# A change to a kernel

A Trainium2 kernel in raw Bass. Each change is traced through the code before it is run; then its result is given, and at the end why.

## The inputs

From the reference program:

~~~python
kernel_name = 'mk_seq_preln_d1_jaxref_r8_bb5e73'
~~~

The reference program's inputs, by name, type and shape:

~~~text
L0_attn_x: float32 [4, 1024, 128]
L0_attn_Wp: float32 [128, 128]
L0_attn_bp: float32 [128]
L0_attn_Wq: float32 [128, 128]
L0_attn_bq: float32 [128]
L0_attn_Wk: float32 [128, 128]
L0_attn_bk: float32 [128]
L0_attn_Wv: float32 [128, 128]
L0_attn_bv: float32 [128]
L0_attn_Wo: float32 [128, 128]
L0_attn_bo: float32 [128]
L0_ffn_shared_w1: float32 [512, 128]
L0_ffn_shared_b1: float32 [512]
L0_ffn_shared_w2: float32 [128, 512]
L0_ffn_shared_b2: float32 [128]
L0_ffn_router_w: float32 [8, 128]
L0_ffn_router_b: float32 [8]
L0_ffn_spec_w1: float32 [8, 512, 128]
L0_ffn_spec_b1: float32 [8, 512]
L0_ffn_spec_w2: float32 [8, 128, 512]
L0_ffn_spec_b2: float32 [8, 128]
~~~

## The kernel

This version passes the check below. Parts that the changes do not touch are left out, as marked.

~~~python
import concourse.bass as bass
from concourse import mybir
from contextlib import ExitStack
P = 128
BATCHES, SEQ, D = 4, 1024, 128
TOKENS = BATCHES * SEQ
HEADS = 16
HEAD_DIM = D // HEADS
NEIGH = 3
FF = 512
FC = FF // P
EXPERTS = 8
EPS = 1e-5
TB = SEQ // P
TILES = TOKENS // P
GROUPS = P // HEADS
GT = SEQ // GROUPS
SLOT = 512
SJ = SLOT // P
REGION = TOKENS + SLOT
PAD_ROW = EXPERTS * REGION
XG_ROWS = PAD_ROW + SLOT
ROW = D + 2
SLOT_TILES = 2 * TOKENS // SLOT + EXPERTS - 1
PAD_TOKEN = 4 * TOKENS
SH_TILES = TOKENS // SLOT
def preln_local_attention_moe(nc, x, attn_w, bo, sw1_t, sb1, sw2_t, sb2, rb,
# ... lines 28 to 30 left out
    ALU = mybir.AluOpType
    ACT = mybir.ActivationFunctionType
    X = mybir.AxisListType.X
    SCALE = float(HEAD_DIM) ** -0.5
    xg = nc.dram_tensor("rows_by_expert", (XG_ROWS, ROW), fp32, kind="Internal").ap()
    yg = nc.dram_tensor("expert_outputs", (2 * TOKENS, D), fp32, kind="Internal").ap()
    with ExitStack() as ctx:
        def sb(name, shape, dt=fp32):
            return ctx.enter_context(nc.sbuf_tensor(name, shape, dt))
        def sem(name):
            return ctx.enter_context(nc.semaphore(name))
        bank = [ctx.enter_context(nc.psum_tensor(f"bank{i}", [P, 512], fp32)) for i in range(8)]
        ident = sb("ident", [P, P])
        score_mask = sb("score_mask", [P, 2 * P - HEADS])
        expand = sb("expand", [P, GROUPS, P], fp32r)
        before = sb("before", [P, P], bf16)
# ... lines 47 to 55 left out
        def part_of(n):
            at[0] += n
            return attn_sb[:, at[0] - n:at[0]]
# ... lines 59 to 77 left out
        sb2_sb = sb("sb2_sb", [P, 1])
        raw = [sb(f"raw{i}", [P, FF]) for i in range(2)]
        sw = sb("sw", [P, 4, FF], fp32r)
        h_hi = sb("h_hi", [P, FC, SLOT], fp32r)
# ... lines 82 to 85 left out
        ARENA = 2 * SEQ + NEIGH * 512 + 3 * (SEQ + 2) + NEIGH * SEQ
        arena = sb("arena", [P, ARENA])
        at = [0]
        def piece(n):
            at[0] += n
            assert at[0] <= ARENA
            return arena[:, at[0] - n:at[0]]
# ... lines 93 to 105 left out
        yt = [piece(SLOT) for _ in range(2)]
# ... lines 107 to 152 left out
        TIN, DOWN, TOUT = 4, 5, 6
        SH_OUT = 7
# ... lines 155 to 158 left out
        W_LOADS = 16 * 3
# ... lines 160 to 189 left out
        t2_ready = sem("t2_ready")
        xt_hi_done, xt_lo_done = sem("xt_hi_done"), sem("xt_lo_done")
# ... lines 192 to 196 left out
        routed = sem("routed")
# ... lines 198 to 225 left out
        sh, ex = Phase("sh"), Phase("ex")
        block = ctx.enter_context(nc.Block())
        def chain(eng, signal):
            n = [0]
            def link(ins):
                n[0] += 1
                ins.then_inc(signal, 1)
                eng.wait_ge(signal, n[0])
            return link
        def wait(eng, signal, value):
            if not isinstance(value, int) or value > 0:
                eng.wait_ge(signal, value)
        def steady(eng, first, last, step):
            assert first % 2 == 0 and (last - first) % 2 == 1
            with eng.Fori(0, (last - first + 1) // 2) as pair:
                for par in range(2):
                    step(eng, pair * 2 + (first + par), par, pair + first // 2)
        def pipeline(eng, tiles, ahead, behind, step, done=0):
            first, last = behind + behind % 2, tiles - 1 - ahead
            if (last - first) % 2 == 0:
                last -= 1
            for i in range(done - ahead, first):
                step(eng, i, i % 2, i // 2)
            steady(eng, first, last, step)
            for i in range(last + 1, tiles + behind):
                step(eng, i, i % 2, i // 2)
        def runs(i, back, tiles):
            return not isinstance(i, int) or 0 <= i - back < tiles
        ACT_HIGH = (1, 3)
        WEIGHT_PIECES = 2 * (EXPERTS + 1)
        POOL_PRODUCTS = 1
        DVE_PIECES = (4, 4)
        PIECES_AT = [4, 6] + [0] * BATCHES
        HALF_GROUPS = GROUPS // 2
        LAST = GROUPS * (BATCHES - 1)
        def neighbours_of(buf, first, n):
            at = buf[:, first:first + n]
            return bass.AP(tensor=at.tensor, offset=at.offset, ap=[list(at.ap[0]), [1, NEIGH], [1, n]])
        def spread_at(use):
            return bank[3 + use % 2] if use < LAST else bank[(3, 4, 0, 1)[(use - LAST) % 4]]
        def weighted_at(c, half):
            return weighted if c < BATCHES - 1 or half == 0 else prod_as_weighted
        def shared_tiles(b):
            return range((b - 2) * SEQ // SLOT, (b - 1) * SEQ // SLOT) if b >= 2 else ()
        SH_FIRST_LEFT = (BATCHES - 2) * SEQ // SLOT
        SH_ROOMY = SH_FIRST_LEFT + 1
        def sh_bank(i, c):
            return bank[c % 2] if i < SH_ROOMY else bank[(0, 1, 3, 4)[c]]
        def sh_hidden(i, c):
            return raw[c % 2][:, :] if i < SH_ROOMY else h_sb[:, c, :]
        def sh_yt(i):
            return raw[0][:, :] if i < SH_ROOMY else yt[i % 2]
        def sh_chunk_before(i, c):
            return FC * i + c - (1 if i < SH_ROOMY else c if i == SH_ROOMY else 3)
        def raw_piece(n):
            if n < 2:
                src, dst = (sw1_t, sw2_t)[n], sw
                e = None
            else:
                e = (n - 2) // 2
                src, dst = (ew1_t, ew2_t)[n % 2][e], w_all[:, e]
            dst = sw[:, :, :] if e is None else w_all[:, e, :, :]
            return src, dst[:, 2 * (n % 2), :], dst[:, 2 * (n % 2) + 1, :]
# ... lines 289 to 323 left out
            def load_rows(sp, i, par, half):
                k = i + 2
                if runs(i, -2, SLOT_TILES):
                    wait(sp, ex.tin, k - 1)
                    wait(sp, ex.idx, k - 1)
                    row = sp.value_load(slot_row[0:1, bass.ds(k, 1)], min_val=0, max_val=PAD_ROW)
                    sp.dma_start(xs[par], xg[bass.ds(row, SLOT), :].rearrange("(j p) c -> p j c", p=P))\
                        .then_inc(ex.rows_in[par], 16)
            def load_tile(sp, i, par, half):
                load_weights(sp, i, par, half, 0)
                load_rows(sp, i, par, half)
                load_weights(sp, i, par, half, 1)
# ... lines 336 to 353 left out
        def _(pool):
# ... lines 355 to 361 left out
            def add_bo(b):
                pool.wait_ge(norm1, b + 1)
                pool.wait_ge(w_in, W_LOADS)
                xb = x_all[:, b * TB:(b + 1) * TB, :]
                g.tensor_tensor(xb, xb, bo_bc[:, :].unsqueeze(1).to_broadcast([P, TB, D]), ALU.add)\
                    .then_inc(bo_added, 1)
            def split_weights(n):
                _, hi, lo = raw_piece(n)
                pool.wait_ge(raw_in[n % 2], 16 * (n // 2 + 1))
                pool.wait_ge(raw_lo, n)
                g.tensor_tensor(hi, raw[n % 2][:, :], one[:, :].to_broadcast([P, FF]), ALU.mult).then_inc(raw_hi, 1)
                pool.wait_ge(raw_hi, n + 1)
                g.tensor_tensor(lo, raw[n % 2][:, :], hi.bitcast(fp32), ALU.subtract).then_inc(raw_lo, 1)
            def scale1(b):
                cols = slice(b * TB, (b + 1) * TB)
                pool.wait_ge(stat1, b + 1)
                link(g.tensor_scalar_add(rstd[:, cols], mv[:, cols, 1], EPS))
                g.tensor_tensor(rstd[:, cols], rstd[:, cols], half_neg[:, cols], ALU.pow).then_inc(pow1, 1)
            def products(b):
                pool.wait_ge(proj_out, 8 * b + 6)
                pool.wait_ge(halo_k, b + 1)
                pool.wait_ge(scores, b)
                g.tensor_tensor(prod, q_sb.unsqueeze(1).to_broadcast([P, NEIGH, SEQ]), neighbours_of(k_sb, 0, SEQ),
                                ALU.mult).then_inc(prod_done, 1)
# ... lines 386 to 405 left out
            link(g.tensor_copy(base[:, :], region_start[:, :]))
            link(g.iota(slot_no[:, :], pattern=[[1, SLOT_TILES]], base=0, channel_multiplier=0,
                        allow_small_or_imprecise_dtypes=True))
            g.memset(ends[:, :, :], 0.0).then_inc(const_ready, 1)
            for b in range(1, BATCHES):
                scale1(b)
            pieces = iter(range(sum(DVE_PIECES), WEIGHT_PIECES))
            for b in range(BATCHES + 2):
                if b < BATCHES:
                    add_bo(b)
                if POOL_PRODUCTS <= b < BATCHES:
                    products(b)
                for _ in range(PIECES_AT[b]):
                    split_weights(next(pieces))
                if b >= 2:
# ... lines 421 to 425 left out
                    pool.wait_ge(norm2, c + 1)
                    pool.wait_ge(routed, c + 1)
                    if c == BATCHES - 1:
                        link(g.memset(pad_rows, 0.0))
# ... lines 430 to 438 left out
            def put_tile(pool, i, par, half):
                k = i - 2
                if runs(i, 2, SLOT_TILES):
                    wait(pool, ex.y_out[par], (half - 1) * 16 * SJ)
                    pool.wait_ge(ex.idx, k + 1)
                    g.tensor_copy(y_row[par][:, :], y_rows[:, bass.ds(k * SJ, SJ)]).then_inc(ex.row, 1)
                    pool.wait_ge(ex.row, k + 1)
                    pool.wait_ge(ex.y, k + 1)
# ... lines 447 to 459 left out
        def _(act):
# ... lines 461 to 467 left out
            def transposed2(act, a, c):
                if 0 <= c < BATCHES:
                    for j in range(2):
                        act.wait_ge(t2_ready, 2 * c + j + 1)
                        a.activation(xt_hi[:, c * SEQ + j * 512:c * SEQ + (j + 1) * 512], bank[5 + j][:, :],
                                     ACT.Copy).then_inc(xt_hi_done, 1)
            def probs_high(act, a, c):
                if 0 <= c < BATCHES:
                    act.wait_ge(probs, c + 1)
                    wait(act, spread, GROUPS * c)
                    a.activation(p_hi[:, :, :], soft[:, :, :], ACT.Copy).then_inc(probs_hi, 1)
            def norm(b, src_tile, r, sh, dst, done):
                for t in range(TB):
                    last = a.activation(dst[:, t, 0:D], x_all[:, b * TB + t, :], ACT.Identity,
                                        bias=sh[:, src_tile + t:src_tile + t + 1],
                                        scale=r[:, src_tile + t:src_tile + t + 1])
                last.then_inc(done, 1)
            def norm1_batch(b):
                wait(act, proj_ready, 8 * (b - 1) + 2 if b else 0)
                act.wait_ge(shift1_done, b + 1)
                norm(b, b * TB, rstd, shift, xn, norm1)
            def load_function(function):
                col = warm_uses[0]
                warm_uses[0] += 1
                a.activation(warm[:, col:col + 1], mv[:, 0, 0:1], function)
            warm_uses = [0]
            def shared_gelu(i):
                for c in range(FC):
                    n = FC * i + c
                    act.wait_ge(sh.up, n + 1)
                    if i != SH_ROOMY:
                        wait(act, sh.h_lo, sh_chunk_before(i, c))
                    if c == 0 and i < SH_ROOMY:
                        act.wait_ge(raw_lo, WEIGHT_PIECES)
                        wait(act, sh.tout, i)
                    bias = sb1_sb[:, c:c + 1]
                    a.activation(sh_hidden(i, c), sh_bank(i, c)[:, :], ACT.Gelu_apprx_tanh, bias=bias)
                    wait(act, sh.down, n - FC + 1)
                    a.activation(h_hi[:, c, :], sh_bank(i, c)[:, :], ACT.Gelu_apprx_tanh, bias=bias)\
                        .then_inc(sh.gelu, 1)
            def shared_out(i):
                act.wait_ge(sh.down, FC * (i + 1))
                wait(act, sh.tout, i - 1)
                a.activation(sh_yt(i), bank[SH_OUT][:, :], ACT.Identity, bias=sb2_sb[:, 0:1]).then_inc(sh.yt, 1)
            norm1_batch(0)
            act.wait_ge(comb_ready, 1)
            a.activation(wcomb[:, :], bank[0][:, 0:3 * D], ACT.Copy).then_inc(comb_w, 1)
            def evacuate(b, j):
                act.wait_ge(proj_ready, 8 * b + j + 1)
                which = j // 2
                dst = (xnt, q_sb, k_sb[:, 1:], v_sb[b % 2][:, 1:])[which][:, (j % 2) * 512:(j % 2 + 1) * 512]
                if which == 0:
                    a.activation(dst, bank[j % 2][:, :], ACT.Copy).then_inc(proj_out, 1)
                else:
                    a.activation(dst, bank[j % 2][:, :], ACT.Identity, bias=bcomb[:, which - 1:which],
                                 scale=SCALE if which == 1 else 1.0).then_inc(proj_out, 1)
            def halo(b, buf, uses, done):
                act.wait_ge(proj_out, 8 * b + uses)
                a.activation(buf[:, 0:1], buf[:, SEQ:SEQ + 1], ACT.Copy)
                a.activation(buf[:, SEQ + 1:SEQ + 2], buf[:, 1:2], ACT.Copy).then_inc(done, 1)
            def exp_scores(c):
                act.wait_ge(shifted, c + 1)
                a.activation(soft[:, :, :], soft[:, :, :], ACT.Exp).then_inc(exps, 1)
# ... lines 531 to 560 left out
                for i in shared_tiles(b)[:1]:
                    shared_out(i)
                for i in shared_tiles(b)[1:]:
                    shared_gelu(i)
                if b >= 2:
                    load_function(ACT.Exp)
            exp_scores(BATCHES - 1)
            transposed2(act, a, BATCHES - 2)
            probs_high(act, a, BATCHES - 1)
            load_function(ACT.Gelu_apprx_tanh)
            for i in range(SH_FIRST_LEFT, SH_TILES):
                shared_out(i - 1)
                shared_gelu(i)
                if i == SH_FIRST_LEFT:
                    transposed2(act, a, BATCHES - 1)
            shared_out(SH_TILES - 1)
            def slot_act(act, i, par, half):
                ph, tiles = ex, SLOT_TILES
                if runs(i, -1, tiles):
                    k = i + 1
                    act.wait_ge(ph.tin, k + 1)
                    wait(act, ph.up, FC * (k - 1))
                    a.activation(xs_hi[1 - par], bank[TIN][:, :], ACT.Copy).then_inc(ph.xs_hi, 1)
                if runs(i, 0, tiles):
                    for c in range(FC):
                        act.wait_ge(ph.up, FC * i + c + 1)
                        wait(act, ph.h_lo, FC * (i - 1) + c + 1)
                        if c in ACT_HIGH:
                            wait(act, ph.down, FC * (i - 1) + c + 1)
                        bias = b_tile[:, bass.ds(i, 1), c:c + 1].rearrange("p a b -> p (a b)")
                        last = a.activation(h_sb[:, c, :], bank[c][:, :], ACT.Gelu_apprx_tanh, bias=bias)
                        if c in ACT_HIGH:
                            last = a.activation(h_hi[:, c, :], bank[c][:, :], ACT.Gelu_apprx_tanh, bias=bias)
                        last.then_inc(ph.gelu, 1)
                if runs(i, 2, tiles):
                    k = i - 2
                    act.wait_ge(ph.tout, k + 1)
                    wait(act, ph.y_out[par], (half - 1) * 16 * SJ)
                    a.activation(y_sb[par], bank[TOUT][:, :].rearrange("p (j d) -> p j d", j=SJ), ACT.Copy)\
                        .then_inc(ph.y, 1)
                if runs(i, 1, tiles):
                    k = i - 1
                    act.wait_ge(ph.down, FC * i)
                    wait(act, ph.tout, k - 1)
                    a.activation(yt[1 - par], bank[DOWN][:, :], ACT.Identity,
                                 bias=b_tile[:, bass.ds(k, 1), FC:FC + 1].rearrange("p a b -> p (a b)")).then_inc(ph.yt, 1)
            slot_act(act, -1, 1, -1)
            act.wait_ge(biases, FC + 1)
# ... lines 609 to 618 left out
        def _(dve):
# ... lines 620 to 630 left out
            def shift1(b):
                cols = slice(b * TB, (b + 1) * TB)
                dve.wait_ge(pow1, b + 1)
                v.scalar_tensor_tensor(shift[:, cols], mv[:, cols, 0], -1.0, rstd[:, cols], ALU.mult, ALU.mult)\
                    .then_inc(shift1_done, 1)
# ... lines 636 to 646 left out
            def softmax_shift(c):
                dve.wait_ge(scores, c + 1)
                wait(dve, probs_lo, c)
                s = scores_at.rearrange("p (n t) -> p n t", n=NEIGH)
                link(v.tensor_reduce(top[:, :], s.rearrange("p n t -> p t n"), X, ALU.max))
                v.tensor_tensor(soft[:, :, :], s, top[:, :].unsqueeze(1).to_broadcast([P, NEIGH, GT]),
                                ALU.subtract).then_inc(shifted, 1)
            def softmax(c):
                dve.wait_ge(exps, c + 1)
                link(v.tensor_reduce(inv[:, :], soft[:, :, :].rearrange("p n t -> p t n"), X, ALU.add))
                link(v.reciprocal(inv[:, :], inv[:, :]))
                v.tensor_tensor(soft[:, :, :], soft[:, :, :], inv[:, :].unsqueeze(1).to_broadcast([P, NEIGH, GT]),
                                ALU.mult).then_inc(probs, 1)
                dve.wait_ge(probs_hi, c + 1)
                v.tensor_tensor(p_lo[:, :, :], soft[:, :, :], p_hi[:, :, :].bitcast(fp32), ALU.subtract)\
                    .then_inc(probs_lo, 1)
            def products(b):
                dve.wait_ge(proj_out, 8 * b + 6)
                dve.wait_ge(halo_k, b + 1)
                wait(dve, scores, b)
                v.tensor_tensor(prod, q_sb.unsqueeze(1).to_broadcast([P, NEIGH, SEQ]), neighbours_of(k_sb, 0, SEQ),
                                ALU.mult).then_inc(prod_done, 1)
            def weigh(c, half):
                dve.wait_ge(halo_v, c + 1)
                for k in range(HALF_GROUPS):
                    use = GROUPS * c + HALF_GROUPS * half + k
                    dve.wait_ge(spread, use + 1)
                    if c < BATCHES - 1 or half == 0:
                        wait(dve, y_ready, 2 * c + half)
                    v.tensor_tensor(weighted_at(c, half)[:, :, k * GT:(k + 1) * GT],
                                    spread_at(use)[:, 0:NEIGH * GT].rearrange("p (n t) -> p n t", n=NEIGH),
                                    neighbours_of(v_sb[c % 2], (HALF_GROUPS * half + k) * GT, GT), ALU.mult)\
                        .then_inc(weighted_v, 1)
            def residual(c, j):
                dve.wait_ge(bo_added, c + 1)
                dve.wait_ge(y_ready, 2 * c + j + 1)
                part = x_all[:, c * TB + 4 * j:c * TB + 4 * j + 4, :]
                v.tensor_tensor(part, bank[5 + j][:, :].rearrange("p (t d) -> p t d", d=D), part, ALU.add)\
                    .then_inc(resid, 1)
                dve.wait_ge(resid, 2 * c + j + 1)
                for t in range(4 * j, 4 * j + 4):
                    last = v.bn_stats(st2[:, t, :], x_all[:, c * TB + t, :])
                if j == 1:
                    link(last)
                    for t in range(TB):
                        last = v.bn_aggr(mv2[:, t, :], st2[:, t, :])
                    link(last)
            def norm2_batch(c):
                link(v.tensor_scalar(rstd2[:, :], mv2[:, :, 1], EPS, None, ALU.add))
                link(v.tensor_scalar(neg_half[:, :], rstd2[:, :], -0.5, None, ALU.mult))
                link(v.tensor_single_scalar(guess[:, :], rstd2[:, :].bitcast(int32), 1, ALU.arith_shift_right))
                link(v.tensor_scalar(rstd2[:, :].bitcast(int32), guess[:, :], -1.0, float(0x5f3759df),
                                     ALU.mult, ALU.add))
                for _ in range(3):
                    link(v.tensor_tensor(square[:, :], rstd2[:, :], rstd2[:, :], ALU.mult))
                    link(v.tensor_tensor(square[:, :], square[:, :], neg_half[:, :], ALU.mult))
                    link(v.scalar_tensor_tensor(rstd2[:, :], square[:, :], 1.5, rstd2[:, :], ALU.add, ALU.mult))
                link(v.scalar_tensor_tensor(shift2[:, :], mv2[:, :, 0], -1.0, rstd2[:, :], ALU.mult, ALU.mult))
                if c >= 2:
                    dve.wait_ge(scattered[c - 2], 16 * 2 * TB)
                    dve.wait_ge(t2_ready, 2 * (c - 1))
                for t in range(TB):
                    last = v.tensor_scalar(rows[c % 2][:, t, 0:D], x_all[:, c * TB + t, :], rstd2[:, t:t + 1],
                                           shift2[:, t:t + 1], ALU.mult, ALU.add)
                last.then_inc(norm2, 1)
                dve.wait_ge(norm2, c + 1)
            def transposed2(c):
                for j in range(2):
                    dve.wait_ge(xt_hi_done, 2 * c + j + 1)
                    cols = slice(c * SEQ + j * 512, c * SEQ + (j + 1) * 512)
                    v.tensor_tensor(xt_lo[:, cols], bank[5 + j][:, :], xt_hi[:, cols].bitcast(fp32), ALU.subtract)\
                        .then_inc(xt_lo_done, 1)
            over = lambda m: m[:, :].unsqueeze(2).to_broadcast([P, TB, EXPERTS])
            by_expert = lambda m: m[:, :].unsqueeze(1).to_broadcast([P, TB, EXPERTS])
            def choose(c):
                dve.wait_ge(logits, c + 1)
                link(v.tensor_tensor(lg[:, :, :], logits_at[:, :, 0, :], by_expert(rb_bc), ALU.add))
                link(v.tensor_tensor(lg[:, :, :], logits_at[:, :, 1, :], lg[:, :, :], ALU.add))
                for best, sel in ((m1, sel1), (m2, sel2)):
                    link(v.tensor_reduce(best[:, :], lg[:, :, :], X, ALU.max))
                    link(v.tensor_tensor(cand[:, :, :], lg[:, :, :], over(best), ALU.is_ge))
                    link(v.tensor_tensor(cand[:, :, :], cand[:, :, :], by_expert(rank_weight), ALU.mult))
                    link(v.tensor_reduce(km[:, :], cand[:, :, :], X, ALU.max))
                    link(v.tensor_tensor(sel[:, :, :], cand[:, :, :], over(km), ALU.is_equal))
                    if sel is sel1:
                        if c >= 2:
                            dve.wait_ge(scattered[c - 2], 16 * 2 * TB)
                        link(v.tensor_scalar(rows[c % 2][:, :, D + 1], km[:, :], -1.0, float(EXPERTS), ALU.mult, ALU.add))
                        link(v.scalar_tensor_tensor(lg[:, :, :], sel1[:, :, :], -3.0e38, lg[:, :, :], ALU.mult, ALU.add))
                v.tensor_tensor(either[:, :, :], sel1[:, :, :], sel2[:, :, :], ALU.add).then_inc(chosen, 1)
                v.tensor_tensor(gap[:, c * TB:(c + 1) * TB], m2[:, :], m1[:, :], ALU.subtract).then_inc(gap_ready, 1)
            def place(c):
                tiles = slice(c * TB, (c + 1) * TB)
                dve.wait_ge(ranks, c + 1)
                link(v.tensor_tensor(slot_at[:, :, :], ranks_at, by_expert(base), ALU.add))
                link(v.tensor_tensor(base[:, :], counts_at, base[:, :], ALU.add))
                link(v.tensor_tensor(sel1[:, :, :], sel1[:, :, :], slot_at[:, :, :], ALU.mult))
                link(v.tensor_tensor(sel2[:, :, :], sel2[:, :, :], slot_at[:, :, :], ALU.mult))
                with nc.allow_low_precision(reason="row numbers are small integers"):
                    link(v.tensor_reduce(pos1[:, tiles], sel1[:, :, :], X, ALU.add))
                    v.tensor_reduce(pos2[:, tiles], sel2[:, :, :], X, ALU.add).then_inc(routed, 1)
                dve.wait_ge(routed, c + 1)
            def shared_split(i, chunks=range(FC)):
                for c in chunks:
                    n = FC * i + c
                    dve.wait_ge(sh.gelu, n + 1)
                    wait(dve, sh.down, n - FC + 1)
                    v.tensor_tensor(h_lo[:, c, :], sh_hidden(i, c), h_hi[:, c, :].bitcast(fp32),
                                    ALU.subtract).then_inc(sh.h_lo, 1)
            def shared_add(i):
                dve.wait_ge(sh.tout, i + 1)
                part = x_all[:, i * SJ:(i + 1) * SJ, :]
                v.tensor_tensor(part, bank[SH_OUT][:, :].rearrange("p (j d) -> p j d", j=SJ), part,
                                ALU.add).then_inc(sh.y, 1)
            def expert_ends():
                v.tensor_copy(pad_at[:, :], base[:, :]).then_inc(ends_known, 1)
            full = [P, SLOT_TILES, EXPERTS]
            def slot_tables():
                link(v.tensor_tensor(n_tiles[:, :], base[:, :], region_start[:, :], ALU.subtract))
                link(v.tensor_scalar(n_int[:, :], n_tiles[:, :], float(SLOT - 1), None, ALU.add))
                link(v.tensor_single_scalar(n_int[:, :], n_int[:, :], SLOT.bit_length() - 1, ALU.arith_shift_right))
                link(v.tensor_copy(n_tiles[:, :], n_int[:, :]))
                link(v.tensor_copy(ends[:, 0, 4:], n_int[:, :]))
                for k in range(3):
                    link(v.tensor_tensor(ends[:, k + 1, 4:], ends[:, k, 4:],
                                         ends[:, k, 4 - (1 << k):4 + EXPERTS - (1 << k)], ALU.add))
                link(v.tensor_tensor(passed, slot_no[:, :].unsqueeze(2).to_broadcast(full),
                                     ends[:, 3, 4:].unsqueeze(1).to_broadcast(full), ALU.is_ge))
                link(v.tensor_reduce(slot_expert[:, :], passed, X, ALU.add))
                link(v.tensor_tensor(passed_n, passed, n_tiles[:, :].unsqueeze(1).to_broadcast(full), ALU.mult))
                link(v.tensor_reduce(n_passed[:, :], passed_n, X, ALU.add))
                link(v.tensor_tensor(n_passed[:, :], slot_no[:, :], n_passed[:, :], ALU.subtract))
                link(v.tensor_scalar(row_of[:, :], slot_expert[:, :], float(REGION), None, ALU.mult))
                link(v.scalar_tensor_tensor(row_f[:, :], n_passed[:, :], float(SLOT), row_of[:, :],
                                            ALU.mult, ALU.add))
                link(v.tensor_scalar(slot_row[:, :], row_f[:, :], float(PAD_ROW), None, ALU.min))
                v.tensor_scalar(slot_w[:, :], slot_expert[:, :], float(EXPERTS - 1), None, ALU.min)\
                    .then_inc(tables, 1)
            def slot_biases():
                dve.wait_ge(bias_in, 16 * 3)
                link(v.tensor_tensor(passed, region_start[:, :].unsqueeze(1).to_broadcast(full),
                                     row_of[:, :].unsqueeze(2).to_broadcast(full), ALU.is_equal))
                for part in range(FC + 1):
                    link(v.tensor_tensor(passed_n, passed, b_all[:, :, part].unsqueeze(1).to_broadcast(full),
                                         ALU.mult))
                    v.tensor_reduce(b_tile[:, :, part], passed_n, X, ALU.add).then_inc(biases, 1)
                    dve.wait_ge(biases, part + 1)
            for b in range(1, BATCHES):
                shift1(b)
            def split_weights(n):
                _, hi, lo = raw_piece(n)
                dve.wait_ge(raw_in[n % 2], 16 * (n // 2 + 1))
                v.tensor_copy(hi, raw[n % 2][:, :]).then_inc(raw_hi, 1)
                dve.wait_ge(raw_hi, n + 1)
                v.tensor_tensor(lo, raw[n % 2][:, :], hi.bitcast(fp32), ALU.subtract).then_inc(raw_lo, 1)
            for b in range(BATCHES):
                if b == 0:
                    for n in range(DVE_PIECES[0]):
                        split_weights(n)
                if b >= 1:
                    softmax_shift(b - 1)
                for i in shared_tiles(b - 1)[1:]:
                    shared_split(i, (2, 3))
                if b >= 1:
                    softmax(b - 1)
                if b < POOL_PRODUCTS:
                    products(b)
                if b == 0:
                    for n in range(DVE_PIECES[0], sum(DVE_PIECES)):
                        split_weights(n)
                if b >= 2:
                    transposed2(b - 2)
                if b >= 1:
                    weigh(b - 1, 0)
                if b >= 2:
                    choose(b - 2)
                for i in shared_tiles(b - 1)[1:]:
                    shared_add(i)
                for i in shared_tiles(b)[:1]:
                    shared_split(i)
                if b >= 2:
                    place(b - 2)
                if b >= 1:
                    weigh(b - 1, 1)
                    residual(b - 1, 0)
                    residual(b - 1, 1)
                for i in shared_tiles(b)[1:]:
                    shared_split(i, (0, 1))
                if b >= 1:
                    norm2_batch(b - 1)
                for i in shared_tiles(b)[:1]:
                    shared_add(i)
            b = BATCHES - 1
            softmax_shift(b)
            shared_split(SH_FIRST_LEFT - 1, (2, 3))
            transposed2(b - 1)
            softmax(b)
            weigh(b, 0)
            weigh(b, 1)
            shared_add(SH_FIRST_LEFT - 1)
            residual(b, 0)
            choose(b - 1)
            residual(b, 1)
            place(b - 1)
            norm2_batch(b)
            shared_split(SH_FIRST_LEFT)
            transposed2(b)
            choose(b)
            shared_add(SH_FIRST_LEFT)
            place(b)
            expert_ends()
            for i in range(SH_FIRST_LEFT + 1, SH_TILES):
                shared_split(i)
                if i == SH_FIRST_LEFT + 1:
                    slot_tables()
                if i > SH_ROOMY:
                    shared_add(i - 1)
            shared_add(SH_TILES - 1)
            slot_biases()
            def slot_dve(dve, i, par, half):
                ph, tiles = ex, SLOT_TILES
                if runs(i, -1, tiles):
                    k, kpar = i + 1, 1 - par
                    dve.wait_ge(ph.rows_in[kpar], (half + par + 1) * 16)
                    v.scalar_tensor_tensor(y_rows[:, bass.ds(k * SJ, SJ)], xs[kpar][:, :, D + 1],
                                           slot_expert[:, bass.ds(k, 1)], xs[kpar][:, :, D],
                                           ALU.is_equal, ALU.add).then_inc(ph.idx, 1)
                    dve.wait_ge(ph.xs_hi, k + 1)
                    v.tensor_tensor(xs_lo[kpar], bank[TIN][:, :], xs_hi[kpar].bitcast(fp32),
                                    ALU.subtract).then_inc(ph.xs_lo, 1)
                if runs(i, 0, tiles):
                    for c in range(FC):
                        dve.wait_ge(ph.gelu, FC * i + c + 1)
                        wait(dve, ph.down, FC * (i - 1) + c + 1)
                        if c not in ACT_HIGH:
                            v.tensor_copy(h_hi[:, c, :], h_sb[:, c, :]).then_inc(ph.h_hi, 1)
                            dve.wait_ge(ph.h_hi, (FC - len(ACT_HIGH)) * i + c // 2 + 1)
                        v.tensor_tensor(h_lo[:, c, :], h_sb[:, c, :], h_hi[:, c, :].bitcast(fp32),
                                        ALU.subtract).then_inc(ph.h_lo, 1)
# ... lines 886 to 899 left out
        def _(pe):
# ... lines 901 to 906 left out
            def project(b, uses):
                for j in uses:
                    use = 8 * b + j
                    wait(pe, proj_out, use - 1)
                    wait(pe, sh.gelu, FC * sum(len(shared_tiles(o)) for o in range(b)) if j < 2 else 0)
                    to = bank[use % 2]
                    if j < 2:
                        if b == 0:
                            pe.wait_ge(comb_w if j == 0 else comb_b, 1)
                        pe.wait_ge(norm1, b + 1)
                        for t in range(4):
                            last = m.transpose(to[:, t * D:(t + 1) * D], xn[:, 4 * j + t, :], ident[:, :])
                    else:
                        if j == 2:
                            pe.wait_ge(comb_w, 1)
                            pe.wait_ge(proj_out, 8 * b + 2)
                        w = (j - 2) // 2
                        last = m.matmul(to[:, :], wcomb[:, w * D:(w + 1) * D], xnt[:, (j % 2) * 512:(j % 2 + 1) * 512],
                                        start=True, stop=True)
                    last.then_inc(proj_ready, 1)
            def score(b):
                pe.wait_ge(prod_done, b + 1)
                wait(pe, shifted, b)
                for grp in range(GROUPS):
                    off = P - HEADS - HEADS * grp
                    last = m.matmul(scores_at, score_mask[:, off:off + P], prod[:, :, grp * GT:(grp + 1) * GT],
                                    start=(grp == 0), stop=(grp == GROUPS - 1))
                last.then_inc(scores, 1)
            def spread_probs(c, half, groups=range(HALF_GROUPS)):
                pe.wait_ge(probs_lo, c + 1)
                for k in groups:
                    use = GROUPS * c + HALF_GROUPS * half + k
                    wait(pe, weighted_v, use - 1 if use < LAST else max(LAST, use - 3))
                    to = spread_at(use)[:, 0:NEIGH * GT]
                    mask = expand[:, HALF_GROUPS * half + k, :]
                    m.matmul(to, mask, p_hi[:, :, :], start=True, stop=False)
                    m.matmul(to, mask, p_lo[:, :, :], start=False, stop=True).then_inc(spread, 1)
            def out_project(c, half):
                pe.wait_ge(weighted_v, (2 * c + half + 1) * HALF_GROUPS)
                wait(pe, xt_lo_done, 2 * (c - 1) + half + 1 if c else 0)
                for t in range(4):
                    for n in range(NEIGH):
                        last = m.matmul(bank[5 + half][:, t * D:(t + 1) * D], weighted_at(c, half)[:, n, t * P:(t + 1) * P],
                                        wo_sb, start=(n == 0), stop=(n == NEIGH - 1))
                last.then_inc(y_ready, 1)
            def transpose2(c):
                pe.wait_ge(norm2, c + 1)
                pe.wait_ge(resid, 2 * (c + 1))
                for j in range(2):
                    for t in range(4):
                        last = m.transpose(bank[5 + j][:, t * D:(t + 1) * D], rows[c % 2][:, 4 * j + t, 0:D], ident[:, :])
                    last.then_inc(t2_ready, 1)
            def router(c):
                pe.wait_ge(xt_lo_done, 2 * (c + 1))
                pe.wait_ge(rw_split, 1)
                wait(pe, routed, c)
                for t in range(TB):
                    cols = slice((c * TB + t) * P, (c * TB + t + 1) * P)
                    to = logits_at[:, t, :, :]
                    m.matmul(to[:, :, :], xt_hi[:, cols], rw_parts[:, :, :], start=True, stop=False)
                    last = m.matmul(to[:, 0, :], xt_lo[:, cols], rw_parts[:, 0, :], start=False, stop=True)
                last.then_inc(logits, 1)
            def rank(c):
                pe.wait_ge(chosen, c + 1)
                to = ranks_at
                m.matmul(to, before[:, :], either[:, :, :], start=True, stop=False, skip_group_check=True)
                for back in range(1, TB):
                    m.matmul(to[:, back:, :], ones_bf[:, :], either[:, 0:TB - back, :], start=False,
                             stop=(back == TB - 1), skip_group_check=True)
                for t in range(TB):
                    last = m.matmul(counts_at, ones_bf[:, :], either[:, t, :],
                                    start=(t == 0), stop=(t == TB - 1), skip_group_check=True)
                last.then_inc(ranks, 1)
            def shared_up(i, chunks=range(FC)):
                pe.wait_ge(xt_lo_done, i + 1)
                if i == 0:
                    pe.wait_ge(raw_lo, 2)
                b = i * SLOT // SEQ + 2
                pe.wait_ge(proj_out, 8 * min(b + 1, BATCHES))
                cols = slice(i * SLOT, (i + 1) * SLOT)
                for c in chunks:
                    wait(pe, sh.gelu, sh_chunk_before(i, c))
                    to, w = sh_bank(i, c)[:, :], sw[:, :, c * P:(c + 1) * P]
                    m.matmul(to, w[:, 0, :], xt_hi[:, cols], start=True, stop=False)
                    m.matmul(to, w[:, 0, :], xt_lo[:, cols], start=False, stop=False)
                    m.matmul(to, w[:, 1, :], xt_hi[:, cols], start=False, stop=True).then_inc(sh.up, 1)
            def shared_down(i):
                wait(pe, sh.y, i)
                for c in range(FC):
                    pe.wait_ge(sh.h_lo, FC * i + c + 1)
                    to, w = bank[SH_OUT][:, :], sw[:, :, c * P:(c + 1) * P]
                    m.matmul(to, w[:, 2, :], h_hi[:, c, :], start=(c == 0), stop=False)
                    m.matmul(to, w[:, 2, :], h_lo[:, c, :], start=False, stop=False)
                    m.matmul(to, w[:, 3, :], h_hi[:, c, :], start=False, stop=(c == FC - 1)).then_inc(sh.down, 1)
            def shared_back(i):
                pe.wait_ge(sh.yt, i + 1)
                for j in range(SJ):
                    last = m.transpose(bank[SH_OUT][:, j * P:(j + 1) * P], sh_yt(i)[:, j * P:(j + 1) * P], ident[:, :])
                last.then_inc(sh.tout, 1)
            for b in range(BATCHES):
                project(b, range(8))
                if b >= 2:
                    transpose2(b - 2)
                for i in shared_tiles(b - 1)[1:]:
# ... lines 1011 to 1032 left out
                    shared_back(i)
                for i in shared_tiles(b)[1:]:
                    shared_up(i)
                score(b)
            b = BATCHES - 1
            transpose2(b - 1)
            shared_down(SH_FIRST_LEFT - 1)
            router(b - 1)
            shared_back(SH_FIRST_LEFT - 1)
            for half in range(2):
                spread_probs(b, half)
            for half in range(2):
                out_project(b, half)
            rank(b - 1)
            shared_up(SH_FIRST_LEFT)
            transpose2(b)
            shared_down(SH_FIRST_LEFT)
            router(b)
            shared_back(SH_FIRST_LEFT)
            for i in range(SH_ROOMY, SH_TILES):
                shared_up(i)
                if i == SH_ROOMY:
                    rank(b)
                else:
                    shared_back(i - 1)
                shared_down(i)
            shared_back(SH_TILES - 1)
            def slot_pe(pe, i, par, half):
                ph, tiles = ex, SLOT_TILES
                if runs(i, -1, tiles):
                    k, kpar = i + 1, 1 - par
                    pe.wait_ge(ph.rows_in[kpar], (half + par + 1) * 16)
                    wait(pe, ph.xs_lo, k)
                    for j in range(SJ):
                        last = m.transpose(bank[TIN][:, j * P:(j + 1) * P], xs[kpar][:, j, 0:D], ident[:, :])
                    last.then_inc(ph.tin, 1)
                if runs(i, 0, tiles):
                    w, hi, lo = stage[par], xs_hi[par], xs_lo[par]
                    pe.wait_ge(ph.w_in[0][par], (half + 1) * 16)
                    pe.wait_ge(ph.xs_lo, i + 1)
                    for c in range(FC):
                        wait(pe, ph.gelu, FC * (i - 1) + c + 1)
                        w_hi, w_lo = w[:, 0, c * P:(c + 1) * P], w[:, 1, c * P:(c + 1) * P]
                        m.matmul(bank[c][:, :], w_hi, hi, start=True, stop=False)
                        m.matmul(bank[c][:, :], w_hi, lo, start=False, stop=False)
                        m.matmul(bank[c][:, :], w_lo, hi, start=False, stop=True).then_inc(ph.up, 1)
                if runs(i, 2, tiles):
                    pe.wait_ge(ph.yt, i - 1)
                    wait(pe, ph.y, i - 2)
                    for j in range(SJ):
                        last = m.transpose(bank[TOUT][:, j * P:(j + 1) * P], yt[par][:, j * P:(j + 1) * P], ident[:, :])
                    last.then_inc(ph.tout, 1)
                if runs(i, 1, tiles):
                    k = i - 1
                    w = stage[1 - par]
                    pe.wait_ge(ph.w_in[1][1 - par], (half + par) * 16)
                    wait(pe, ph.yt, k)
                    for c in range(FC):
                        pe.wait_ge(ph.h_lo, FC * k + c + 1)
                        w_hi, w_lo = w[:, 2, c * P:(c + 1) * P], w[:, 3, c * P:(c + 1) * P]
                        m.matmul(bank[DOWN][:, :], w_hi, h_hi[:, c, :], start=(c == 0), stop=False)
                        m.matmul(bank[DOWN][:, :], w_hi, h_lo[:, c, :], start=False, stop=False)
                        m.matmul(bank[DOWN][:, :], w_lo, h_hi[:, c, :], start=False, stop=(c == FC - 1))\
                            .then_inc(ph.down, 1)
            pipeline(pe, SLOT_TILES, 1, 2, slot_pe)
    return nc
def kernel(**inputs):
# ... lines 1100 to 1122 left out
    for name, a in arrays.items():
        arrays[name] = a = np.ascontiguousarray(a)
        args[name] = nc.dram_tensor(name, a.shape, mybir.dt.from_np(a.dtype), kind="ExternalInput").ap()
    out = nc.dram_tensor("out", (BATCHES, SEQ, D), mybir.dt.float32, kind="ExternalOutput").ap()
# ... lines 1127 to 1130 left out
~~~

## The check

Each version is built for the chip and then run in the instruction-level simulator with its race detector on. The run must end, and the outputs must be finite and agree with the reference within bounds. A version can fail by a data race, a semaphore race, a deadlock, NaN or inf, wrong values, a read of memory that it has not written, or a refusal by the build. The simulator fills memory that was never written with NaN and refuses most reads of bytes that still belong to an earlier tile.

## Change 1, to the kernel above

~~~diff
--- before.py
+++ after.py
@@ -236,14 +236,13 @@
             if not isinstance(value, int) or value > 0:
                 eng.wait_ge(signal, value)
         def steady(eng, first, last, step):
-            assert first % 2 == 0 and (last - first) % 2 == 1
-            with eng.Fori(0, (last - first + 1) // 2) as pair:
-                for par in range(2):
-                    step(eng, pair * 2 + (first + par), par, pair + first // 2)
+            assert first % 2 == 0 and (last - first) % 4 == 3
+            with eng.Fori(0, (last - first + 1) // 4) as quad:
+                for k in range(4):
+                    step(eng, quad * 4 + (first + k), k % 2, quad * 2 + (first + k) // 2)
         def pipeline(eng, tiles, ahead, behind, step, done=0):
             first, last = behind + behind % 2, tiles - 1 - ahead
-            if (last - first) % 2 == 0:
-                last -= 1
+            last -= (last - first + 1) % 4
             for i in range(done - ahead, first):
                 step(eng, i, i % 2, i // 2)
             steady(eng, first, last, step)
@@ -254,8 +253,8 @@
         ACT_HIGH = (1, 3)
         WEIGHT_PIECES = 2 * (EXPERTS + 1)
         POOL_PRODUCTS = 1
-        DVE_PIECES = (4, 4)
-        PIECES_AT = [4, 6] + [0] * BATCHES
+        DVE_PIECES = 5
+        PIECES_AT = [3, 10] + [0] * BATCHES
         HALF_GROUPS = GROUPS // 2
         LAST = GROUPS * (BATCHES - 1)
         def neighbours_of(buf, first, n):
@@ -268,11 +267,13 @@
         def shared_tiles(b):
             return range((b - 2) * SEQ // SLOT, (b - 1) * SEQ // SLOT) if b >= 2 else ()
         SH_FIRST_LEFT = (BATCHES - 2) * SEQ // SLOT
-        SH_ROOMY = SH_FIRST_LEFT + 1
+        SH_ROOMY = SH_FIRST_LEFT
         def sh_bank(i, c):
             return bank[c % 2] if i < SH_ROOMY else bank[(0, 1, 3, 4)[c]]
         def sh_hidden(i, c):
             return raw[c % 2][:, :] if i < SH_ROOMY else h_sb[:, c, :]
+        def sh_out(i):
+            return bank[SH_OUT] if i < SH_ROOMY else bank[6 + i % 2]
         def sh_yt(i):
             return raw[0][:, :] if i < SH_ROOMY else yt[i % 2]
         def sh_chunk_before(i, c):
@@ -409,7 +410,7 @@
             g.memset(ends[:, :, :], 0.0).then_inc(const_ready, 1)
             for b in range(1, BATCHES):
                 scale1(b)
-            pieces = iter(range(sum(DVE_PIECES), WEIGHT_PIECES))
+            pieces = iter(range(DVE_PIECES, WEIGHT_PIECES))
             for b in range(BATCHES + 2):
                 if b < BATCHES:
                     add_bo(b)
@@ -501,14 +502,15 @@
                         act.wait_ge(raw_lo, WEIGHT_PIECES)
                         wait(act, sh.tout, i)
                     bias = sb1_sb[:, c:c + 1]
-                    a.activation(sh_hidden(i, c), sh_bank(i, c)[:, :], ACT.Gelu_apprx_tanh, bias=bias)
-                    wait(act, sh.down, n - FC + 1)
-                    a.activation(h_hi[:, c, :], sh_bank(i, c)[:, :], ACT.Gelu_apprx_tanh, bias=bias)\
-                        .then_inc(sh.gelu, 1)
+                    last = a.activation(sh_hidden(i, c), sh_bank(i, c)[:, :], ACT.Gelu_apprx_tanh, bias=bias)
+                    if i < SH_ROOMY or c in ACT_HIGH:
+                        wait(act, sh.down, n - FC + 1)
+                        last = a.activation(h_hi[:, c, :], sh_bank(i, c)[:, :], ACT.Gelu_apprx_tanh, bias=bias)
+                    last.then_inc(sh.gelu, 1)
             def shared_out(i):
                 act.wait_ge(sh.down, FC * (i + 1))
                 wait(act, sh.tout, i - 1)
-                a.activation(sh_yt(i), bank[SH_OUT][:, :], ACT.Identity, bias=sb2_sb[:, 0:1]).then_inc(sh.yt, 1)
+                a.activation(sh_yt(i), sh_out(i)[:, :], ACT.Identity, bias=sb2_sb[:, 0:1]).then_inc(sh.yt, 1)
             norm1_batch(0)
             act.wait_ge(comb_ready, 1)
             a.activation(wcomb[:, :], bank[0][:, 0:3 * D], ACT.Copy).then_inc(comb_w, 1)
@@ -564,15 +566,18 @@
                     shared_gelu(i)
                 if b >= 2:
                     load_function(ACT.Exp)
+            transposed2(act, a, BATCHES - 2)
             exp_scores(BATCHES - 1)
-            transposed2(act, a, BATCHES - 2)
+            shared_out(SH_FIRST_LEFT - 1)
             probs_high(act, a, BATCHES - 1)
             load_function(ACT.Gelu_apprx_tanh)
-            for i in range(SH_FIRST_LEFT, SH_TILES):
+            shared_gelu(SH_FIRST_LEFT)
+            transposed2(act, a, BATCHES - 1)
+            shared_out(SH_FIRST_LEFT)
+            shared_gelu(SH_FIRST_LEFT + 1)
+            for i in range(SH_FIRST_LEFT + 2, SH_TILES):
+                shared_gelu(i)
                 shared_out(i - 1)
-                shared_gelu(i)
-                if i == SH_FIRST_LEFT:
-                    transposed2(act, a, BATCHES - 1)
             shared_out(SH_TILES - 1)
             def slot_act(act, i, par, half):
                 ph, tiles = ex, SLOT_TILES
@@ -751,12 +756,15 @@
                     n = FC * i + c
                     dve.wait_ge(sh.gelu, n + 1)
                     wait(dve, sh.down, n - FC + 1)
+                    if i >= SH_ROOMY and c not in ACT_HIGH:
+                        v.tensor_copy(h_hi[:, c, :], sh_hidden(i, c)).then_inc(sh.h_hi, 1)
+                        dve.wait_ge(sh.h_hi, (FC - len(ACT_HIGH)) * (i - SH_ROOMY) + c // 2 + 1)
                     v.tensor_tensor(h_lo[:, c, :], sh_hidden(i, c), h_hi[:, c, :].bitcast(fp32),
                                     ALU.subtract).then_inc(sh.h_lo, 1)
             def shared_add(i):
                 dve.wait_ge(sh.tout, i + 1)
                 part = x_all[:, i * SJ:(i + 1) * SJ, :]
-                v.tensor_tensor(part, bank[SH_OUT][:, :].rearrange("p (j d) -> p j d", j=SJ), part,
+                v.tensor_tensor(part, sh_out(i)[:, :].rearrange("p (j d) -> p j d", j=SJ), part,
                                 ALU.add).then_inc(sh.y, 1)
             def expert_ends():
                 v.tensor_copy(pad_at[:, :], base[:, :]).then_inc(ends_known, 1)
@@ -800,9 +808,6 @@
                 dve.wait_ge(raw_hi, n + 1)
                 v.tensor_tensor(lo, raw[n % 2][:, :], hi.bitcast(fp32), ALU.subtract).then_inc(raw_lo, 1)
             for b in range(BATCHES):
-                if b == 0:
-                    for n in range(DVE_PIECES[0]):
-                        split_weights(n)
                 if b >= 1:
                     softmax_shift(b - 1)
                 for i in shared_tiles(b - 1)[1:]:
@@ -812,7 +817,7 @@
                 if b < POOL_PRODUCTS:
                     products(b)
                 if b == 0:
-                    for n in range(DVE_PIECES[0], sum(DVE_PIECES)):
+                    for n in range(DVE_PIECES):
                         split_weights(n)
                 if b >= 2:
                     transposed2(b - 2)
@@ -824,10 +829,11 @@
                     shared_add(i)
                 for i in shared_tiles(b)[:1]:
                     shared_split(i)
+                if b >= 1:
+                    weigh(b - 1, 1)
                 if b >= 2:
                     place(b - 2)
                 if b >= 1:
-                    weigh(b - 1, 1)
                     residual(b - 1, 0)
                     residual(b - 1, 1)
                 for i in shared_tiles(b)[1:]:
@@ -838,16 +844,16 @@
                     shared_add(i)
             b = BATCHES - 1
             softmax_shift(b)
+            transposed2(b - 1)
             shared_split(SH_FIRST_LEFT - 1, (2, 3))
-            transposed2(b - 1)
             softmax(b)
+            choose(b - 1)
             weigh(b, 0)
+            place(b - 1)
             weigh(b, 1)
             shared_add(SH_FIRST_LEFT - 1)
             residual(b, 0)
-            choose(b - 1)
             residual(b, 1)
-            place(b - 1)
             norm2_batch(b)
             shared_split(SH_FIRST_LEFT)
             transposed2(b)
@@ -855,14 +861,14 @@
             shared_add(SH_FIRST_LEFT)
             place(b)
             expert_ends()
-            for i in range(SH_FIRST_LEFT + 1, SH_TILES):
+            shared_split(SH_FIRST_LEFT + 1)
+            slot_tables()
+            for i in range(SH_FIRST_LEFT + 2, SH_TILES):
                 shared_split(i)
-                if i == SH_FIRST_LEFT + 1:
-                    slot_tables()
-                if i > SH_ROOMY:
-                    shared_add(i - 1)
+                shared_add(i - 1)
+                if i == SH_FIRST_LEFT + 2:
+                    slot_biases()
             shared_add(SH_TILES - 1)
-            slot_biases()
             def slot_dve(dve, i, par, half):
                 ph, tiles = ex, SLOT_TILES
                 if runs(i, -1, tiles):
@@ -927,6 +933,7 @@
             def score(b):
                 pe.wait_ge(prod_done, b + 1)
                 wait(pe, shifted, b)
+                wait(pe, routed, b - 1)
                 for grp in range(GROUPS):
                     off = P - HEADS - HEADS * grp
                     last = m.matmul(scores_at, score_mask[:, off:off + P], prod[:, :, grp * GT:(grp + 1) * GT],
@@ -991,17 +998,17 @@
                     m.matmul(to, w[:, 0, :], xt_lo[:, cols], start=False, stop=False)
                     m.matmul(to, w[:, 1, :], xt_hi[:, cols], start=False, stop=True).then_inc(sh.up, 1)
             def shared_down(i):
-                wait(pe, sh.y, i)
+                wait(pe, sh.y, i if i <= SH_ROOMY else i - 1)
                 for c in range(FC):
                     pe.wait_ge(sh.h_lo, FC * i + c + 1)
-                    to, w = bank[SH_OUT][:, :], sw[:, :, c * P:(c + 1) * P]
+                    to, w = sh_out(i)[:, :], sw[:, :, c * P:(c + 1) * P]
                     m.matmul(to, w[:, 2, :], h_hi[:, c, :], start=(c == 0), stop=False)
                     m.matmul(to, w[:, 2, :], h_lo[:, c, :], start=False, stop=False)
                     m.matmul(to, w[:, 3, :], h_hi[:, c, :], start=False, stop=(c == FC - 1)).then_inc(sh.down, 1)
             def shared_back(i):
                 pe.wait_ge(sh.yt, i + 1)
                 for j in range(SJ):
-                    last = m.transpose(bank[SH_OUT][:, j * P:(j + 1) * P], sh_yt(i)[:, j * P:(j + 1) * P], ident[:, :])
+                    last = m.transpose(sh_out(i)[:, j * P:(j + 1) * P], sh_yt(i)[:, j * P:(j + 1) * P], ident[:, :])
                 last.then_inc(sh.tout, 1)
             for b in range(BATCHES):
                 project(b, range(8))
@@ -1036,26 +1043,28 @@
                 score(b)
             b = BATCHES - 1
             transpose2(b - 1)
+            router(b - 1)
             shared_down(SH_FIRST_LEFT - 1)
-            router(b - 1)
             shared_back(SH_FIRST_LEFT - 1)
-            for half in range(2):
-                spread_probs(b, half)
-            for half in range(2):
-                out_project(b, half)
+            spread_probs(b, 0)
             rank(b - 1)
+            out_project(b, 0)
+            spread_probs(b, 1)
+            out_project(b, 1)
             shared_up(SH_FIRST_LEFT)
             transpose2(b)
             shared_down(SH_FIRST_LEFT)
             router(b)
             shared_back(SH_FIRST_LEFT)
-            for i in range(SH_ROOMY, SH_TILES):
+            shared_up(SH_FIRST_LEFT + 1)
+            rank(b)
+            for i in range(SH_FIRST_LEFT + 2, SH_TILES):
                 shared_up(i)
-                if i == SH_ROOMY:
-                    rank(b)
-                else:
-                    shared_back(i - 1)
-                shared_down(i)
+                shared_down(i - 1)
+                if i > SH_FIRST_LEFT + 2:
+                    shared_back(i - 2)
+            shared_back(SH_TILES - 2)
+            shared_down(SH_TILES - 1)
             shared_back(SH_TILES - 1)
             def slot_pe(pe, i, par, half):
                 ph, tiles = ex, SLOT_TILES
~~~

### Trace

1. The diff, in order.
- `steady`/`pipeline`: unroll by four instead of two, with `last` trimmed modulo 4.
- `DVE_PIECES` 5, `PIECES_AT` [3, 10]: `raw`, `raw_hi`, `raw_lo`.
- `SH_ROOMY` goes from 5 to 4: it moves tile 4's hidden buffer, yt and up banks.
- New `sh_out`: bank 7 below tile 4, else `bank[6 + i % 2]`.
- `shared_gelu`: the second gelu only for rooms below 4 or c in (1, 3).
- `shared_out`, `shared_add`, `shared_down`, `shared_back` use `sh_out`.
- ACT tail is reordered.
- `shared_split`: a copy into `h_hi` with `sh.h_hi`.
- DVE loop and tail are reordered, `slot_biases` comes earlier.
- `score`: extra wait on `routed`.
- `shared_down`: `sh.y` wait loosened to i - 1 above tile 4.
- PE tail is reordered and skewed.

2. Does the unrolled pipeline still cover each tile? SLOT_TILES = 16 + 7 = 23. For PE, ahead 1 and behind 2 give first = 2 and last = 21; (21 - 2 + 1) % 4 = 0, so last stays 21, and 19 % 4 = 3 satisfies the assert. The prologue runs -1..1, five trips of four run 2..21, and the tail runs 22..24. In general, subtracting (last - first + 1) % 4 makes the count a multiple of four. `first` is even, so parity k % 2 is right, and half = quad * 2 + (first + k) // 2 equals i // 2. First trip: i = 2, half 1; k = 3: i = 5, half 2. This is sound.

3. Do the weight pieces add up? DVE takes 0..4, Pool takes 3 + 10 = 13, which are 5..17, for a total of 18 = 2 * 9. Pool's piece 5 waits `raw_lo` >= 5, so `raw_hi` counts by the two engines stay ordered. ACT's `raw_lo` 18 wait falls in batch 2, while Pool does its last piece in its b = 1 pass. `products(1)` precedes those pieces and needs only batch 1 projections and scores. Nothing circular is visible; lines 1011 to 1032 and 531 to 560 are left out.

4. Moved `weigh(b - 1, 1)` and the new `score` wait: `score(3)` waits `routed` 2, which `place(1)` gives in DVE's b = 3 pass; `score(2)` waits 1, from `place(0)` in b = 2. `place` needs `ranks`, whose PE place in the loop is left out. The value itself is reachable, and DVE's `weigh` needs only spreads.

5. Tail around batch 3's attention. PE: transpose2(2), router(2), down(3), back(3), spread(3,0), rank(2), out(3,0), spread(3,1), out(3,1). Router(2) waits `xt_lo_done` 6, given by DVE's `transposed2(2)`, which follows `softmax_shift(3)`, so the score bank has been read before. Back(3) waits `sh.yt` 4: ACT gives it after `exp_scores(3)`, which needs `shifted` 4, already issued by DVE. Spread uses 24..27 wait `weighted_v` 24. `choose(2)` needs only router(2), and `place(2)` needs rank(2), which needs `chosen` 3. Use 28 waits max(24, 25) = 25, and weigh(3,0) reaches 28. No cycle.

6. Up banks and hidden buffer of tile 4: `sh_chunk_before(4, c)` = 16 + c - c = 16, so PE waits `sh.gelu` 16. Banks 0, 1, 3, 4 were last read by `weigh(3, ·)`; out_project(3,1) waited `weighted_v` 32 earlier on PE, so those reads are finished. ACT skips the `h_lo` wait at i = 4, the first shared use of `h_sb`. Any arena overlap lies in left-out lines, but `sh.up` 17 comes after all of out_project on PE. Tile 5 waits `gelu` 17 + c, which is tile 4's chunk in that same bank. Closed.

7. `sh.h_hi` counts: tile 4, c = 0 gives 1, c = 2 gives 2; tile 5 gives 3 and 4. For c = 0 or 2 only DVE writes `h_hi`, after `sh.down` n - 3, so the previous tile's matmuls have finished with that chunk. ACT does the same for c = 1, 3. Closed; the Phase class itself is left out.

8. Who else owns bank 6 when tile 4 first uses it? `sh_out(4)`: 4 < SH_ROOMY is false, so it is `bank[6 + 0]` = bank 6. The previous choice was bank 7. PE's tail runs
`shared_up(SH_FIRST_LEFT)`, `transpose2(b)`, `shared_down(SH_FIRST_LEFT)`, `router(b)`.
`transpose2(3)` writes `bank[5 + j]`, so j = 1 fills bank 6 and raises `t2_ready` to 8. Its readers are ACT's `transposed2`, `bank[5 + j]` into `xt_hi`, and DVE's `transposed2`, the same bank minus `xt_hi`, which raises `xt_lo_done` to 8.

9. Does `shared_down(4)` wait for these readers? Its waits are `wait(pe, sh.y, i if i <= SH_ROOMY else i - 1)`, value 4, met by `shared_add(3)` before `residual(3, 0)`, and `pe.wait_ge(sh.h_lo, FC * i + c + 1)`, 17 for c = 0. `h_lo` 17 comes from DVE's `shared_split(SH_FIRST_LEFT)`, which stands immediately before `transposed2(b)` in DVE order. Hence it cannot imply the DVE read of bank 6. On ACT, `shared_gelu(4)` raises `sh.gelu` 17..20 and only then comes `transposed2(act, a, BATCHES - 1)`; even `h_lo` 20 depends on `gelu` 20, still before the ACT read. The first wait naming `xt_lo_done` 8 is in `router(3)`, after `shared_down(4)`.

10. Concrete interleaving: `h_lo` reaches 17 after the first chunk. PE issues the matmul with `start=(c == 0)`, writing all 512 columns of bank 6. ACT's read of transposed columns 3584..4095 in bank 6 is unordered with it, and DVE's later read too. The Trainium skill's PSUM page says two engines on one bank and quadrant at once collide, and that nothing in the hardware arbitrates. Besides the race, `xt_hi`/`xt_lo` would take partial sums of the down product. Can an edge arise another way? `t2_ready` only orders the transposes before the readers, so the write-after-read direction has none.

11. Remaining tail: down(5) uses bank 7, whose last reader `shared_add(3)` is covered by `sh.y` 4. Down(6) waits `sh.y` 5, covering tile 4's add in bank 6; down(7) waits 6. DVE's add(5) needs back(5), which follows down(6), whose `h_lo` 28 comes from split(6), before add(5). ACT's gelu(7), c = 1, waits `sh.down` 26 from down(6). No cycle.

12. Weighing: loop unroll, piece split, attention reordering and skewed tail all hold. The bank 6 fault is independent of timing as a missing order: no semaphore separates tile 4's down matmuls from the reads of batch 3's transpose. The path to it meets no earlier deadlock or refusal. The wrong values are a consequence of the same place. The forecast is that the race detector reports bank 6 first.

Verdict before the run: it fails with a data race (chance of passing: 4 in 100).

### Result

The version failed with a data race.

~~~text
PsumBankConflict: PSUM bank conflict (core 0): Activation READ(bank6) and the earlier PE WRITE(bank6) both use PSUM bank 6, partitions 0-31, and nothing orders them: the earlier instruction is PE instruction #505 and engine Activation is only synchronized with PE instructions through #504.
Prior Instruction I-3832 :  PE Matmult wait:S[sh_h_lo]>=17 out=[dt.float32@bank6_set:[[512, 128], [1, 512]]] in=[dt.float32r@h_hi_set:[[2048, 128], [1, 512]], dt.float32r@sw_set+1024:[[2048, 128], [1, 128]]] start_tensor_calc=True stop_tensor_calc=False tile_size=(128, 128) tile_position=(0, 0) 
Current Instruction I-1443 : ACT Activation wait:S[t2_ready]>=8 out=[dt.float32r@xt_hi_set+3584:[[4096, 128], [1, 512]]] in=[dt.float32@bank6_set:[[512, 128], [1, 512]], 0, 1, 0] func=ActivationFunctionType.Copy  update:S[xt_hi_done]++1
~~~

## Trying a fix

Step 9 already found this fault. I-3832 is tile 4's first down matmul, waiting `sh.h_lo` 17. I-1443 is ACT's bank 6 read, waiting `t2_ready` 8. Swapping the parity in `sh_out` moves tile 4 to bank 7, guarded by `sh.y` 4.

~~~diff
--- before.py
+++ after.py
@@ -274,5 +274,5 @@
             return raw[c % 2][:, :] if i < SH_ROOMY else h_sb[:, c, :]
         def sh_out(i):
-            return bank[SH_OUT] if i < SH_ROOMY else bank[6 + i % 2]
+            return bank[SH_OUT] if i < SH_ROOMY else bank[SH_OUT - i % 2]
         def sh_yt(i):
             return raw[0][:, :] if i < SH_ROOMY else yt[i % 2]
~~~

Tile 5 now takes bank 6 first, after `router(3)` has waited for `xt_lo_done` 8. Tiles 6 and 7 wait for `sh.y` 5 and 6, which cover the adds of tiles 4 and 5. The new risk is tile 7 in bank 6, which is `TOUT`; the first expert use follows DVE signals issued after `shared_add(7)`. No count changes. Arena overlaps and loads in left-out lines remain a risk. Chance of passing: 86 in 100.

The patched version passed the check.

The run confirms that the swapped parity closes the reported pair and that no second fault stops the simulator; the patched version was not run on a chip. It cures the fault and adds no wait. Tiles 4 to 7 still alternate between banks 7 and 6, so no part of the change is given up. The printed lines show no second place that needs mending.

## Why change 1 failed

The rule behind the code and the message: something, here a wait, must order the last readers of a bank and quadrant on every engine before PE rewrites it. Before the change, every tile's down product used bank 7, and the `sh.y` wait covered its last reader, the previous tile's `shared_add`. After the change tile 4's down product went to bank 6, and its wait for `sh.y` 4 does not cover the ACT and DVE reads of batch 3's transpose there.

A run on a chip could go wrong too (not run): the Trainium skill's PSUM page says that such pairs, when they access the bank at the same time, are not arbitrated and raise `PSUM_COLLISION`. A matmul that lands first also replaces the transposed data with partial sums.

The trace in hindsight. The forecast of the trace was right, and steps 8 to 10 decided it.

Step 3 is false in "needs only batch 1 projections and scores": `products(1)` also waits `halo_k` 2, and the `scores` 1 it waits for is batch 0's. Step 4 is false in "DVE's `weigh` needs only spreads": it also waits `halo_v` c + 1 and `y_ready` 2 * c + half, so 5 for `weigh(2, 1)`. Step 5 is false in "`choose(2)` needs only router(2)": it also waits `scattered[0]` at 16 * 2 * 8 = 256, which `norm2_batch(2)` has already waited for on DVE.

Steps 3 to 7 rest partly on left-out lines. The patched version keeps the unroll, the piece split and the reordered tail, so in the simulator these did not deadlock or race. The trace named no second fault, and the run showed none.

To carry over. When a change gives an accumulator a PSUM bank that another stage also uses, list that stage's last readers on every engine and find, before the first new write on PE, a wait that covers them. A wait on data produced earlier in a reader's queue does not cover the reader.
